# Reassignment of PSUM banks between the score-maximum pass and the expert layer in a software-pipelined attention and mixture-of-experts kernel

A Trainium2 kernel in raw Bass, reviewed for correctness before it was run.

## The reference

~~~python
import numpy as np
import jax
import jax.numpy as jnp
def _softmax(x, axis=-1):
    return jax.nn.softmax(x, axis=axis)
def _gelu(x):
    return jax.nn.gelu(x, approximate=True)
def _silu(x):
    return jax.nn.silu(x)
def _sigmoid(x):
    return jax.nn.sigmoid(x)
def _layernorm(x, axis=-1, eps=1e-05):
    m = jnp.mean(x, axis=axis, keepdims=True)
    v = jnp.var(x, axis=axis, keepdims=True)
    return (x - m) / jnp.sqrt(v + eps)
def _scatter_add(tgt, idx, src, axis=0):
    return tgt.at[idx].add(src)
def _segment_sum(src, seg, n):
    return jax.ops.segment_sum(src, seg, n)
kernel_name = 'mk_flamingo_gated_d1_seqx_r8_15deea'
def setup_inputs(seed: int=0):
    np.random.seed(seed)
    _w = jnp.asarray
    def _rec_inputs():
        import jax
        import jax.numpy as jnp
        _rk = jax.random.key(seed)
        x = -0.0002928 + 1 * jax.random.normal(jax.random.fold_in(_rk, 1), (8, 256, 128), jnp.float32)
        _lenS = 256 - jax.random.randint(jax.random.fold_in(_rk, 7), (8,), 0, max(1, 256 // 4) + 1, jnp.int32)
        _lenS2 = 512 - jax.random.randint(jax.random.fold_in(_rk, 8), (8,), 0, max(1, 512 // 4) + 1, jnp.int32)
        _ctx_1024P = jax.random.normal(jax.random.fold_in(_rk, 11), (8, 16, 128), jnp.float32)
        _ctx_1024c = jax.random.dirichlet(jax.random.fold_in(_rk, 511), 0.3 * jnp.ones((16,), jnp.float32), (8, 512))
        _ctx_1024t = jnp.einsum('bsk,bkd->bsd', _ctx_1024c, _ctx_1024P)
        _ctx_1024t = _ctx_1024t * jax.lax.rsqrt(jnp.mean(jnp.square(_ctx_1024t)) + 1e-12) * 0.953939
        ctx_1024 = -1.39393e-06 + 0.999914 * (_ctx_1024t + 0.3 * jax.random.normal(jax.random.fold_in(_rk, 611), (8, 512, 128), jnp.float32))
        _validS = jnp.arange(256)[None, :] < _lenS[:, None]
        _validS2 = jnp.arange(512)[None, :] < _lenS2[:, None]
        _causal = jnp.tril(jnp.ones((256, 256), dtype=bool))
        mask_BxSxS2_bf0 = jnp.logical_not(jnp.ones((8, 256, 512), dtype=bool))
        _g = jax.random.normal(jax.random.fold_in(_rk, 9001), (2, 1), jnp.float32)
        _g = jnp.sign(_g) * jnp.maximum(jnp.abs(_g), 1.0) + (_g == 0) * 1.0
        g_xattn = _g[0]
        g_ffn = _g[1]
        return (x, ctx_1024, mask_BxSxS2_bf0, g_xattn, g_ffn)
    x, ctx_1024, mask_BxSxS2_bf0, g_xattn, g_ffn = _rec_inputs()
    def _L0_xattn_setup():
        import jax, jax.numpy as jnp
        import numpy as np
        D_MODEL = 128
        NUM_HEADS = 16
        D_K = D_MODEL // NUM_HEADS
        def _split_heads(x):
            B, S, _ = x.shape
            return x.reshape(B, S, NUM_HEADS, D_K).transpose(0, 2, 1, 3)
        key = jax.random.key(seed)
        ks = jax.random.split(key, 8)
        B, S = (2, 256)
        scale = 1.0 / np.sqrt(D_MODEL)
        return {'query': jax.random.normal(ks[0], (B, S, D_MODEL), jnp.float32), 'key': jax.random.normal(ks[1], (B, S, D_MODEL), jnp.float32), 'value': jax.random.normal(ks[2], (B, S, D_MODEL), jnp.float32), 'mask': jnp.zeros((B, S, S), dtype=bool), 'W_Q': jax.random.normal(ks[3], (D_MODEL, D_MODEL), jnp.float32) * scale, 'W_K': jax.random.normal(ks[4], (D_MODEL, D_MODEL), jnp.float32) * scale, 'W_V': jax.random.normal(ks[5], (D_MODEL, D_MODEL), jnp.float32) * scale, 'W_O': jax.random.normal(ks[6], (D_MODEL, D_MODEL), jnp.float32) * scale}
    _L0_xattn_all = _L0_xattn_setup()
    _L0_xattn_in = {k: v for k, v in _L0_xattn_all.items() if k in ('W_Q', 'W_K', 'W_V', 'W_O')}
    del _L0_xattn_all
    def _L0_ffn_setup():
        import jax, jax.numpy as jnp
        import numpy as np
        NUM_EXPERTS = 8
        TOP_K = 2
        key = jax.random.key(seed)
        ks = jax.random.split(key, 6)
        B, S, D, H, E = (4, 128, 128, 256, NUM_EXPERTS)
        x = jax.random.normal(ks[0], (B, S, D), dtype=jnp.float32)
        Wg = jax.random.normal(ks[1], (D, E), dtype=jnp.float32) * 0.02
        W1 = jax.random.normal(ks[2], (E, D, H), dtype=jnp.float32) * 0.02
        b1 = jax.random.normal(ks[3], (E, H), dtype=jnp.float32) * 0.02
        W2 = jax.random.normal(ks[4], (E, H, D), dtype=jnp.float32) * 0.02
        b2 = jax.random.normal(ks[5], (E, D), dtype=jnp.float32) * 0.02
        return {'x': x, 'Wg': Wg, 'W1': W1, 'b1': b1, 'W2': W2, 'b2': b2}
    _L0_ffn_all = _L0_ffn_setup()
    _L0_ffn_in = {k: v for k, v in _L0_ffn_all.items() if k in ('Wg', 'W1', 'b1', 'W2', 'b2')}
    del _L0_ffn_all
    return {'x': x, 'ctx_1024': ctx_1024, 'mask_BxSxS2_bf0': mask_BxSxS2_bf0, 'g_xattn': g_xattn, 'g_ffn': g_ffn, 'L0_xattn_W_Q': _L0_xattn_in['W_Q'], 'L0_xattn_W_K': _L0_xattn_in['W_K'], 'L0_xattn_W_V': _L0_xattn_in['W_V'], 'L0_xattn_W_O': _L0_xattn_in['W_O'], 'L0_ffn_Wg': _L0_ffn_in['Wg'], 'L0_ffn_W1': _L0_ffn_in['W1'], 'L0_ffn_b1': _L0_ffn_in['b1'], 'L0_ffn_W2': _L0_ffn_in['W2'], 'L0_ffn_b2': _L0_ffn_in['b2']}
def reference(x, ctx_1024, mask_BxSxS2_bf0, g_xattn, g_ffn, L0_xattn_W_Q, L0_xattn_W_K, L0_xattn_W_V, L0_xattn_W_O, L0_ffn_Wg, L0_ffn_W1, L0_ffn_b1, L0_ffn_W2, L0_ffn_b2):
    import jax
    import jax.numpy as jnp
    def _L0_xattn_ref(query, key, value, mask, W_Q, W_K, W_V, W_O):
        import jax, jax.numpy as jnp
        import numpy as np
        D_MODEL = 128
        NUM_HEADS = 16
        D_K = D_MODEL // NUM_HEADS
        def _split_heads(x):
            B, S, _ = x.shape
            return x.reshape(B, S, NUM_HEADS, D_K).transpose(0, 2, 1, 3)
        Q = _split_heads(jnp.einsum('bsd,ed->bse', query, W_Q))
        K = _split_heads(jnp.einsum('bsd,ed->bse', key, W_K))
        V = _split_heads(jnp.einsum('bsd,ed->bse', value, W_V))
        scores = jnp.einsum('bhqd,bhkd->bhqk', Q, K) / jnp.sqrt(jnp.float32(D_K))
        m = mask[:, None, :, :]
        scores = jnp.where(m, -jnp.inf, scores)
        attn = jax.nn.softmax(scores, axis=-1)
        attn = jnp.where(jnp.isnan(attn), 0.0, attn)
        out = jnp.einsum('bhqk,bhkd->bhqd', attn, V)
        B, H, S, _ = out.shape
        out = out.transpose(0, 2, 1, 3).reshape(B, S, D_MODEL)
        return jnp.einsum('bsd,ed->bse', out, W_O)
    def _L0_ffn_ref(x, Wg, W1, b1, W2, b2):
        import jax, jax.numpy as jnp
        import numpy as np
        NUM_EXPERTS = 8
        TOP_K = 2
        B, S, D = x.shape
        E, _, H = W1.shape
        OUT = W2.shape[2]
        xm = x.reshape(-1, D)
        logits = xm @ Wg
        probs = jax.nn.softmax(logits, axis=-1)
        topk_p, topk_i = jax.lax.top_k(probs, TOP_K)
        flat_e = topk_i.reshape(-1)
        flat_p = topk_p.reshape(-1)
        order = jnp.argsort(flat_e)
        tok_idx = order // TOP_K
        e_sorted = flat_e[order]
        p_sorted = flat_p[order]
        xs = xm[tok_idx]
        y = jnp.zeros((xs.shape[0], OUT), dtype=xs.dtype)
        for e in range(E):
            h = jax.nn.relu(xs @ W1[e] + b1[e])
            ye = h @ W2[e] + b2[e]
            m = (e_sorted == e)[:, None].astype(xs.dtype)
            y = y + m * ye
        y = y * p_sorted[:, None]
        out = jnp.zeros((B * S, OUT), dtype=y.dtype).at[tok_idx].add(y)
        return out.reshape(B, S, OUT)
    x = x + jnp.tanh(g_xattn[0]) * _L0_xattn_ref(_layernorm(x, axis=-1), ctx_1024, ctx_1024, mask_BxSxS2_bf0, L0_xattn_W_Q, L0_xattn_W_K, L0_xattn_W_V, L0_xattn_W_O)
    x = x + jnp.tanh(g_ffn[0]) * _L0_ffn_ref(_layernorm(x, axis=-1), L0_ffn_Wg, L0_ffn_W1, L0_ffn_b1, L0_ffn_W2, L0_ffn_b2)
    return x
_drawn_inputs = setup_inputs
def setup_inputs(seed=0):
    import zlib
    import numpy as np
    out = dict(_drawn_inputs(seed))
    spreads = {}
    factors = {'L0_ffn_Wg': 5.845,
     'L0_ffn_W1': 6.698,
     'L0_ffn_b1': 8.0,
     'L0_ffn_W2': 5.54,
     'L0_ffn_b2': 8.0}
    for name, (base, spread) in spreads.items():
        noise = np.random.default_rng([zlib.crc32(name.encode()), seed]).standard_normal(out[name].shape)
        drawn = base * np.exp(spread * noise) if base else spread * noise
        out[name] = jnp.asarray(drawn.astype(out[name].dtype))
    for name, factor in factors.items():
        out[name] = (out[name] * factor).astype(out[name].dtype)
    return out
~~~

## The kernel before

This version passed the check below.

Parts that the change does not touch are left out, as marked.

~~~python
from contextlib import ExitStack
import concourse.bass as bass
from concourse import mybir
F32 = mybir.dt.float32
BF16 = mybir.dt.bfloat16
U8 = mybir.dt.uint8
U32 = mybir.dt.uint32
I32 = mybir.dt.int32
ALU = mybir.AluOpType
ACT = mybir.ActivationFunctionType
AX_X = mybir.AxisListType.X
P = 128
B = 8
S = 256
S2 = 512
D = 128
H = 16
DK = D // H
QT = S // P
KC = S2 // P
PAIRS = H // 2
E = 8
HC = 2
VW = 32
UNITS = 2 * PAIRS
GROUPS = 4
SCALE = 1.0 / float(DK) ** 0.5
EPS = 1e-5
MASKED = -1e30
TWO_ONES = 1.0 + 0x3F80 * 2.0 ** -23
LOWEST = -1e29
Q_RUNS = [(0, 3, 1), (0, 2, 1), (0, 1, 1)]
K_RUNS = [(0, 1, 3), (1, 1, 2), (2, 1, 1)]
TERMS = 6
QK_ROWS = TERMS * DK
M_ROWS = 2
SCRATCH_DMAS = 2 * len(Q_RUNS)
STACK_DMAS = 2 * 2
MAX_DMAS = 2
HALF = PAIRS // 2
MX_UNITS = [(i, qt) for i in range(PAIRS) for qt in range(QT)]
HIDDEN_SLOTS = {11 + 2 * x: x for x in range(3)}
LATER_HIDDEN_SLOTS = {2 * x - 5: x for x in range(3, E)}
OUT_SLOTS = {14: 0}
LATER_OUT_SLOTS = {2 * x - 2: x for x in range(1, E)}
ADD_SLOTS = {4 * p + 1: p for p in range(E // 2)}
ROUTE_STEPS = 9
class Batch:
    def __init__(self, r, off):
        self.n = 2 * r + off
        self.turn = r + off // 2
        self.par = off % 2
        self.first = isinstance(self.n, int) and self.n == 0
        self.early = isinstance(self.n, int) and self.n < 2
    def tiles(self):
# ... lines 56 to 63 left out
def later_steps(engine, step):
    def at(r, off):
        return tuple(Batch(r, off + k) if not isinstance(r, int) or 0 <= off + k < B else None for k in (2, 1, 0, -1, -2))
    for s in (-1, 0, 1):
        step(*at(0, s))
# ... lines 69 to 73 left out
def build(nc, x, ctxT, mask, gates, wqT, wkT, wvT, woT, wg, w1, b1, w2, b2, eye, out):
    with ExitStack() as stack:
        def sb(name, shape, dt):
            return stack.enter_context(nc.sbuf_tensor(name, shape, dt))
        def sem(name):
            return stack.enter_context(nc.semaphore(name))
# ... lines 80 to 120 left out
        den = sb("den", [P, 16], F32)
        rden = sb("rden", [P, 16], F32)
        att_n = sb("att_n", [P, QT, D], F32)
        att_nT = sb("att_nT", [P, S], F32)
        h_sb = sb("h_sb", [P, 4, HC, S], F32)
        acc = [sb(f"acc{p}", [P, QT, D], F32) for p in range(2)]
        logit_top = sb("logit_top", [P, QT, 8], F32)
        logit_d = sb("logit_d", [P, QT, E], F32)
        expert_e = sb("expert_e", [P, QT, E], F32)
        expert_sum = sb("expert_sum", [P, QT], F32)
        expert_inv = sb("expert_inv", [P, QT], F32)
        expert_p = sb("expert_p", [P, QT, E], F32)
        top_p = sb("top_p", [P, QT, 8], F32)
        top_i = sb("top_i", [P, QT, 8], U32)
        top_f = sb("top_f", [P, QT, 2], F32)
        is_top = sb("is_top", [P, 2, QT, E], F32)
        chosen = sb("chosen", [P, QT, E], F32)
        expert_no = sb("expert_no", [P, QT, E], F32)
        route_w = [sb(f"route_w{p}", [P, QT, E], F32) for p in range(2)]
        route_wT = sb("route_wT", [E, S], F32)
        any_col = sb("any_col", [P, 1], F32)
        any_row = sb("any_row", [1, 1], F32)
        any_flag = sb("any_flag", [1, 1], I32)
        bank = [stack.enter_context(nc.psum_tensor(f"bank{i}", [P, 512], F32)) for i in range(4, 8)]
        st_bank = stack.enter_context(nc.psum_tensor("st_bank", [P, 2, 512], F32))
        mx_bank = stack.enter_context(nc.psum_tensor("mx_bank", [P, 2, 512], F32))
        av_bank, h_bank, y_bank, misc = bank
        k_scratch = nc.dram_tensor("k_scratch", [2, 2, TERMS * DK, PAIRS, S2], BF16, kind="Internal").ap()
        q_scratch = nc.dram_tensor("q_scratch", [2, 2, TERMS * DK, PAIRS, S], BF16, kind="Internal").ap()
        max_scratch = nc.dram_tensor("max_scratch", [2, 2, M_ROWS * 2 * HALF, S], BF16, kind="Internal").ap()
        x_in = sem("x_in")
        x_rest_in = sem("x_rest_in")
        w_in = sem("w_in")
        mask_in = sem("mask_in")
        ffn_in = sem("ffn_in")
        batch_mask_in = [sem(f"batch_mask_in{p}") for p in range(2)]
        ctx_in = [sem(f"ctx_in{p}") for p in range(2)]
        max_scratch_out = sem("max_scratch_out")
        q_scratch_out = sem("q_scratch_out")
        k_scratch_out = sem("k_scratch_out")
        stack_in = [[sem(f"stack_in{p}_{half}") for half in range(2)] for p in range(2)]
        neg_max_in = [[sem(f"neg_max_in{p}_{half}") for half in range(2)] for p in range(2)]
        out_done = sem("out_done")
        stack_ones = sem("stack_ones")
        v_filled = sem("v_filled")
        numbers_set = sem("numbers_set")
        eye_b_set = sem("eye_b_set")
        half_set = sem("half_set")
        gates_set = sem("gates_set")
        any_col_set = sem("any_col_set")
# ... lines 171 to 189 left out
        mx_mm = sem("mx_mm")
        mx_read = sem("mx_read")
        neg_max_step = sem("neg_max_step")
        neg_max_mm = sem("neg_max_mm")
# ... lines 194 to 224 left out
        out_ready = sem("out_ready")
        block = stack.enter_context(nc.Block())
        @block.sync
        def _(sp):
            x_tiles = x.rearrange("b (t p) d -> p (b t) d", p=P)
            mask_tiles = mask.rearrange("b (t p) k -> p (b t) k", p=P)
            def load_ctx(n):
                if not n.early:
                    hold(sp, v_mm, count(n, 1, -1))
                sp.dma_start(ctx_sb[n.par][:, :], ctxT[bass.ds(n.n, 1)].rearrange("b d k -> d (b k)")
                             ).then_inc(ctx_in[n.par], 16)
            def load_mask(n):
                if not n.early:
                    hold(sp, maskb_ready, count(n, 1, -1))
                sp.dma_start(mask_sb[n.par][:, :, :], mask_tiles[:, n.tiles(), :]).then_inc(batch_mask_in[n.par], 16)
# ... lines 240 to 247 left out
            def write_scratch(p):
                for parts, scratch, _, runs, high, low, written in jobs:
                    hold(sp, high, count(p, 1, 1))
                    hold(sp, low, count(p, 2, 2))
                    if not p.early:
                        hold(sp, stack_in[p.par][1], 16 * STACK_DMAS * p.turn)
                    for j in range(2):
# ... lines 255 to 263 left out
            def read_stacks(p, half):
                if p.early:
                    sp.wait_ge(stack_ones, 2)
                else:
                    hold(sp, st_mm, count(p, 2 * UNITS, -4 * UNITS + UNITS * (half + 1)))
                pairs = slice(half * HALF, (half + 1) * HALF)
                for _, scratch, rows, _, _, _, written in jobs:
# ... lines 271 to 274 left out
            def max_rows(a, half):
                hold(sp, neg_maxT_ready, count(a, 2, half + 1))
                if not a.early:
                    hold(sp, neg_max_in[a.par][half], 16 * MAX_DMAS * a.turn)
                sp.dma_start(max_scratch[a.par, half], neg_maxT[:, :]).then_inc(max_scratch_out, 16)
# ... lines 280 to 312 left out
        def _(gp):
# ... lines 314 to 323 left out
            def low_parts(a, parts, rest, rest_ready, low_ready, written):
                gp.wait_ge(rest_ready, count(a, 1, 1))
                if not a.first:
                    hold(gp, written, count(a, 16 * SCRATCH_DMAS, 0))
                gp.tensor_scalar(parts[:, 1, :], rest[:, :], 1.0, 1.0, ALU.mult, ALU.mult).then_inc(low_ready, 1)
# ... lines 329 to 333 left out
            def mask_bias(a):
                if not a.early:
                    gp.wait_ge(st_mm, count(a, 2 * UNITS, -2 * UNITS))
                hold(gp, batch_mask_in[a.par], 16 * (a.turn + 1))
                gp.tensor_scalar(maskb[a.par][:, :, :], mask_sb[a.par][:, :, :], MASKED, 1.0, ALU.mult, ALU.mult
                                 ).then_inc(maskb_ready, 1)
            def step(p, a, b, c, d):
                if p:
                    rstd(p, ln1_step, rstd1, rstd1_ready)
                if p and p.first:
                    constants()
                if a:
# ... lines 346 to 355 left out
        def _(pe):
            def transpose_x(p, b):
                pe.wait_ge(xn_ready, count(p, 1, 1))
                if p.first:
                    pe.wait_ge(w_in, 64)
                if b:
                    pe.wait_ge(neg_maxT_ready, count(b, 2, 2))
                for t in range(QT):
                    mm = pe.transpose(misc[:, t * P:(t + 1) * P], xn[:, t, :], eye_f[:, :])
                mm.then_inc(xnT_mm, 1)
            def project_q(p):
                pe.wait_ge(xnT_ready, count(p, 1, 1))
                pe.matmul(misc[:, 0:S], wq_sb[:, :], xnT[:, :], start=True, stop=True).then_inc(q_mm, 1)
            def project_k(p, c):
                pe.wait_ge(ctx_in[p.par], 16 * (p.turn + 1))
                pe.wait_ge(q_rest_ready, count(p, 1, 1))
                if c:
                    pe.wait_ge(att_n_ready, count(c, 2, 2))
                pe.matmul(misc[:, :], wk_sb[:, :], ctx_sb[p.par][:, :], start=True, stop=True).then_inc(k_mm, 1)
            def project_v(a, p, c):
                if c:
                    pe.wait_ge(att_nT_ready, count(c, 1, 1))
                elif p:
                    pe.wait_ge(k_rest_ready, count(p, 1, 1))
                for ch in range(KC):
                    mm = pe.matmul(misc[:, ch * P:(ch + 1) * P], ctx_sb[a.par][:, ch * P:(ch + 1) * P], wv_sb[:, :],
                                   start=True, stop=True)
                mm.then_inc(v_mm, 1)
            def max_scores(a, v, masked, spare):
                i, qt = MX_UNITS[v]
                if v % (UNITS // 2) == 0:
                    pe.wait_ge(stack_in[a.par][v // (UNITS // 2)], 16 * STACK_DMAS * (a.turn + 1))
                if v == 0:
                    if masked:
                        pe.wait_ge(eye_b_set, 1)
                        pe.wait_ge(maskb_ready, count(a, 1, 1))
                target = st_bank if spare and v % 2 else mx_bank
                if spare:
                    if v >= 2:
                        pe.wait_ge(mx_read, count(a, UNITS, v - 1))
                else:
                    pe.wait_ge(mx_read, count(a, UNITS, v))
                for j in range(2):
                    r0 = 64 * j
                    mm = pe.matmul(target[:, j, :], q_stack[a.par][r0:r0 + QK_ROWS, i, qt * P:(qt + 1) * P],
                                   k_stack[a.par][r0:r0 + QK_ROWS, i, :], start=True, stop=not masked)
                if masked:
                    for j in range(2):
                        mm = pe.matmul(target[:, j, :], eye_b[:, :], maskb[a.par][:, qt, :], start=False, stop=True)
                mm.then_inc(mx_mm, 1)
            def transpose_max(n, half, c, d):
                pe.wait_ge(neg_max_step, count(n, 6, 3 * (half + 1)))
                if half == 0:
                    pe.wait_ge(eye_b_set, 1)
                    if c:
                        pe.wait_ge(x2_ready, count(c, 1, 1))
                    else:
                        pe.wait_ge(v_ready, count(n, 1, 1))
                elif d:
                    pe.wait_ge(acc_set, count(d, 1, 1))
                elif c:
                    pe.wait_ge(att_n_ready, count(c, 2, 1))
                out_t = misc[:, :].bitcast(BF16)
                for t in range(QT):
                    mm = pe.transpose(out_t[0:M_ROWS * 2 * HALF, t * P:(t + 1) * P],
                                      neg_max_parts[:, t, :, :].rearrange("p m h -> p (m h)"), eye_b[:, :])
                mm.then_inc(neg_max_mm, 1)
            def scores(b, u, masked):
                i, half = divmod(u, 2)
                if u % (UNITS // 2) == 0:
                    pe.wait_ge(neg_max_in[b.par][u // (UNITS // 2)], 16 * MAX_DMAS * (b.turn + 1))
                if b.first and u == 0:
                    pe.wait_ge(mx_read, UNITS)
                else:
                    pe.wait_ge(probs_ready, count(b, 2 * UNITS, 2 * u))
                for cc in range(2):
                    for j in range(2):
                        r0, ch = 64 * j, 2 * half + cc
                        rows = QK_ROWS + M_ROWS
                        mm = pe.matmul(st_bank[:, j, cc * S:(cc + 1) * S],
                                       k_stack[b.par][r0:r0 + rows, i, ch * P:(ch + 1) * P],
                                       q_stack[b.par][r0:r0 + rows, i, :], start=True, stop=True, skip_group_check=masked)
                        if masked:
                            for t in range(QT):
                                mm = pe.matmul(st_bank[:, j, cc * S + t * P:cc * S + (t + 1) * P],
                                               maskb[b.par][:, t, ch * P:(ch + 1) * P], eye_b[:, :],
                                               start=False, stop=True, skip_group_check=True)
                        if cc == 1:
                            mm.then_inc(st_mm, 1)
            def values(b, g, ch):
                if ch == 0:
                    pe.wait_ge(probs_ready, count(b, 2 * UNITS, 8 * (g + 1)))
                    if g == 0:
                        pe.wait_ge(v_ready, count(b, 1, 1))
                    if g % 2 == 0 and not (b.first and g == 0):
                        pe.wait_ge(att_ready, count(b, 2, g // 2))
                for jj in range(4):
                    unit = 2 * (jj // 2) + ch // 2
                    cc = ch % 2
                    mm = pe.matmul(av_bank[VW * jj:VW * (jj + 1), (g % 2) * S:(g % 2 + 1) * S],
                                   v_sb[b.par][:, ch, 4 * g + jj, :],
                                   probs[:, g % 2, unit, jj % 2, cc * S:(cc + 1) * S],
# ... lines 458 to 460 left out
            def transpose_heads(n, hh, p, a, b, c, d):
                pe.wait_ge(att_ready, count(n, 2, hh + 1))
                if hh == 1:
# ... lines 464 to 467 left out
                    elif d:
                        pe.wait_ge(acc_set, count(d, 1, 1))
                else:
                    if c:
                        pe.wait_ge(logits_read, count(c, 1, 1))
                    elif a:
                        pe.wait_ge(neg_maxT_ready, count(a, 2, 1))
                for t in range(QT):
                    for gl in range(2):
                        k = 2 * t + gl
                        mm = pe.transpose(misc[:, k * P:(k + 1) * P], att_sb[:, gl, t * P:(t + 1) * P], eye_f[:, :])
                mm.then_inc(attT_mm, 1)
            def transpose_normed(c, p):
# ... lines 481 to 483 left out
                for t in range(QT):
                    mm = pe.transpose(misc[:, t * P:(t + 1) * P], att_n[:, t, :], eye_f[:, :])
                mm.then_inc(att_nT_mm, 1)
            def project_out(c, a):
                pe.wait_ge(att_nT_ready, count(c, 1, 1))
                if c.first:
                    pe.wait_ge(ffn_in, 16 * 7)
                if a:
                    pe.wait_ge(v_ready, count(a, 1, 1))
                for t in range(QT):
                    mm = pe.matmul(misc[:, t * P:(t + 1) * P], att_nT[:, t * P:(t + 1) * P], wo_sb[:, :],
                                   start=True, stop=True)
                mm.then_inc(proj_mm, 1)
            def transpose_x2(c, a):
# ... lines 498 to 500 left out
                for t in range(QT):
                    mm = pe.transpose(misc[:, t * P:(t + 1) * P], xn2[:, t, :], eye_f[:, :])
                mm.then_inc(xn2T_mm, 1)
            def gate(c):
                pe.wait_ge(xn2T_ready, count(c, 1, 1))
                for t in range(QT):
                    mm = pe.matmul(misc[:, t * E:(t + 1) * E], xn2T[c.par][:, t * P:(t + 1) * P], wg_sb[:, :],
                                   start=True, stop=True)
                mm.then_inc(logits_mm, 1)
            def transpose_route(c, b):
                pe.wait_ge(route_ready, count(c, 1, 1))
                if b:
                    pe.wait_ge(att_n_ready, count(b, 2, 1))
                for t in range(QT):
                    mm = pe.transpose(misc[0:E, t * P:(t + 1) * P], route_w[c.par][:, t, :], eye_f[:, :])
                mm.then_inc(routeT_mm, 1)
            def bias2(c):
                pe.wait_ge(routeT_ready, count(c, 1, 1))
                for t in range(QT):
                    mm = pe.matmul(misc[:, t * P:(t + 1) * P], route_wT[:, t * P:(t + 1) * P], b2_sb[:, :],
                                   start=True, stop=True)
                mm.then_inc(b2_mm, 1)
            def hidden(n, x_, spare):
                if x_ == 0:
                    pe.wait_ge(xn2T_ready, count(n, 1, 1))
                if spare:
                    bank_x = mx_bank[:, x_ % 2, :]
                    pe.wait_ge(mx_read, B * UNITS)
                    pe.wait_ge(h_ready, count(n, 2 * E, 2 * x_ - 2))
                else:
                    bank_x = h_bank[:, :]
                    if not (n.first and x_ == 0):
                        pe.wait_ge(h_ready, count(n, 2 * E, 2 * x_))
                for ch in range(HC):
                    mm = pe.matmul(bank_x[:, ch * S:(ch + 1) * S], w1_sb[:, x_, ch * P:(ch + 1) * P],
                                   xn2T[n.par][:, :], start=True, stop=True)
                mm.then_inc(h_mm, 1)
            def expert_out(n, x_):
                pe.wait_ge(h_ready, count(n, 2 * E, 2 * x_ + 2))
                el = x_ % 2
                if el == 0 and not (n.first and x_ == 0):
                    pe.wait_ge(acc_step, count(n, 2 * E, 2 * x_))
                for t in range(QT):
                    k = 2 * el + t
                    for ch in range(HC):
                        mm = pe.matmul(y_bank[:, k * P:(k + 1) * P], h_sb[:, x_ % 4, ch, t * P:(t + 1) * P],
                                       w2_sb[:, x_, ch, :], start=(ch == 0), stop=(ch == HC - 1))
                mm.then_inc(y_mm, 1)
            def step_of(masked):
                def step(p, a, b, c, d):
                    for slot in range(UNITS):
                        if b:
                            scores(b, slot, masked)
                        if a:
                            max_scores(a, slot, masked, spare=not b)
                        if slot < 4 and c:
                            values(c, 3, slot)
                        if slot >= 4 and b:
                            values(b, slot // 4 - 1, slot % 4)
                        if c and slot in HIDDEN_SLOTS:
                            hidden(c, HIDDEN_SLOTS[slot], spare=not a)
                        if d and slot in LATER_HIDDEN_SLOTS:
                            hidden(d, LATER_HIDDEN_SLOTS[slot], spare=not a)
                        if c and slot in OUT_SLOTS:
                            expert_out(c, OUT_SLOTS[slot])
                        if d and slot in LATER_OUT_SLOTS:
                            expert_out(d, LATER_OUT_SLOTS[slot])
                        if b and slot == 0:
                            transpose_max(b, 1, c, d)
                        if p and slot == 1:
                            transpose_x(p, b)
                        if p and slot == 3:
                            project_q(p)
                        if c and slot == 4:
                            transpose_heads(c, 1, p, a, b, None, d)
                        if p and slot == 5:
                            project_k(p, c)
                        if c and slot == 6:
# ... lines 579 to 598 left out
            pe.wait_ge(k_rest_ready, 1)
            pe.transpose(misc[0:1, 0:P], any_col[:, :], eye_f[:, :]).then_inc(any_mm, 1)
            pe.wait_ge(any_flag_set, 1)
            any_masked = pe.value_load(any_flag[0:1, 0:1])
# ... lines 603 to 607 left out
        def _(act):
            act.wait_ge(ffn_in, 16)
            act.activation(gate_t[:, :], gates_sb[:, :], ACT.Tanh).then_inc(gates_set, 1)
            def copy_xnT(a):
                act.wait_ge(xnT_mm, count(a, 1, 1))
                act.copy(xnT[:, :], misc[:, 0:S]).then_inc(xnT_ready, 1)
            def high_part(a, mm, written, parts, width, ready):
                act.wait_ge(mm, count(a, 1, 1))
                if not a.first:
                    act.wait_ge(written, count(a, 16 * SCRATCH_DMAS, 0))
                act.copy(parts[:, 0, :], misc[:, 0:width]).then_inc(ready, 1)
            def copy_v(a):
                act.wait_ge(v_mm, count(a, 1, 1))
                if a.first:
                    act.wait_ge(v_filled, 4)
                if not a.early:
                    act.wait_ge(av_mm, count(a, 4, -4))
                act.copy(v_sb[a.par][:, :, :, 0:DK].rearrange("p c h d -> p (c h) d"),
                         misc[:, :].rearrange("p (c d) -> p c d", d=DK)).then_inc(v_ready, 1)
            def exps(b, u):
                g = u // 4
                for j in range(2):
                    act.wait_ge(st_mm, count(b, 2 * UNITS, 2 * u + j + 1))
                    if j == 0 and u % 4 == 0 and not (b.first and g < 2):
                        act.wait_ge(av_mm, count(b, 4, g - 1))
                    act.activation(probs[:, g % 2, u % 4, j, :], st_bank[:, j, :], ACT.Exp, scale=SCALE
                                   ).then_inc(probs_ready, 1)
            def copy_heads(b, hh):
                act.wait_ge(av_mm, count(b, 4, 2 * hh + 2))
                if not (b.first and hh == 0):
                    act.wait_ge(attT_mm, count(b, 2, hh))
                act.copy(att_sb[:, :, :].rearrange("p g s -> p (g s)"), av_bank[:, :]).then_inc(att_ready, 1)
            def copy_normed(c):
                act.wait_ge(att_nT_mm, count(c, 1, 1))
                act.copy(att_nT[:, :], misc[:, 0:S]).then_inc(att_nT_ready, 1)
            def copy_x2T(c):
                act.wait_ge(xn2T_mm, count(c, 1, 1))
                act.copy(xn2T[c.par][:, :], misc[:, 0:S]).then_inc(xn2T_ready, 1)
            def route_exp(c):
                act.wait_ge(logits_read, count(c, 1, 1))
                act.activation(expert_e[:, :, :], logit_d[:, :, :], ACT.Exp).then_inc(expert_e_ready, 1)
            def copy_routeT(c):
                act.wait_ge(routeT_mm, count(c, 1, 1))
                act.copy(route_wT[:, :], misc[0:E, 0:S]).then_inc(routeT_ready, 1)
            def set_acc(c):
                act.wait_ge(b2_mm, count(c, 1, 1))
                act.copy(acc[c.par][:, :, :].rearrange("p t d -> p (t d)"), misc[:, 0:S]).then_inc(acc_set, 1)
            def relu(n, x_, spare):
                bank_x = mx_bank[:, x_ % 2, :] if spare else h_bank[:, :]
                if not (n.first and x_ < 4):
                    act.wait_ge(y_mm, count(n, E, x_ - 3))
                act.wait_ge(h_mm, count(n, E, x_ + 1))
                for ch in range(HC):
                    act.activation(h_sb[:, x_ % 4, ch, :], bank_x[:, ch * S:(ch + 1) * S], ACT.Relu,
                                   bias=b1_sb[:, x_, ch:ch + 1]).then_inc(h_ready, 1)
            def step(p, a, b, c, d):
                for slot in range(UNITS):
                    if b:
                        exps(b, slot)
                    if c and slot == 3:
                        copy_heads(c, 1)
                    if b and slot == 11:
                        copy_heads(b, 0)
                    if c and slot in HIDDEN_SLOTS:
                        relu(c, HIDDEN_SLOTS[slot], spare=not a)
                    if d and slot in LATER_HIDDEN_SLOTS:
                        relu(d, LATER_HIDDEN_SLOTS[slot], spare=not a)
                    if p and slot == 1:
                        copy_xnT(p)
                    if p and slot == 3:
                        high_part(p, q_mm, q_scratch_out, q_parts, S, q1_ready)
                    if p and slot == 5:
# ... lines 680 to 696 left out
        def _(dve):
            def statistics(n, step_sem):
                for t in range(QT):
                    dve.bn_stats(ln_stats[:, t, :], x_all[:, bass.ds(2 * n.n + t, 1), :].rearrange("p t d -> p (t d)")
                                 ).then_inc(step_sem, 1)
                hold(dve, step_sem, count(n, 5, 2))
                for t in range(QT):
                    dve.bn_aggr(ln_mv[:, t, :], ln_stats[:, t, :]).then_inc(step_sem, 1)
                dve.wait_ge(step_sem, count(n, 5, 4))
                dve.tensor_scalar(var_eps[:, :], ln_mv[:, :, 1], EPS, None, ALU.add).then_inc(step_sem, 1)
            def layernorm(n, rstd_ready, rstd, dst, dst_free, ready):
                dve.wait_ge(rstd_ready, count(n, 1, 1))
                if not n.first:
                    dve.wait_ge(dst_free, count(n, 1, 0))
                for t in range(QT):
                    ln = dve.tensor_scalar(dst[:, t, :], x_all[:, bass.ds(2 * n.n + t, 1), :].rearrange("p t d -> p (t d)"),
                                           ln_mv[:, t, 0:1], rstd[:, t:t + 1], ALU.subtract, ALU.mult)
                ln.then_inc(ready, 1)
            def rest(a, high, parts, dst, width, low, ready):
                dve.wait_ge(high, count(a, 1, 1))
                if not a.first:
                    dve.wait_ge(low, count(a, 2, 0))
                dve.tensor_tensor(dst[:, :], misc[:, 0:width], parts[:, 0, :], ALU.subtract).then_inc(ready, 1)
            def reduce_max(a, v, spare):
                i, qt = MX_UNITS[v]
                source = st_bank if spare and v % 2 else mx_bank
                dve.wait_ge(mx_mm, count(a, UNITS, v + 1))
                dve.tensor_reduce(row_max[:, qt, :, i], source[:, :, :], AX_X, ALU.max).then_inc(mx_read, 1)
            def negate_max(a, half):
                dve.wait_ge(mx_read, count(a, UNITS, UNITS // 2 * (half + 1)))
                pairs = slice(half * HALF, (half + 1) * HALF)
                dve.tensor_scalar(neg_max[:, :, :, :], row_max[:, :, :, pairs], LOWEST, -1.0, ALU.max, ALU.mult
                                  ).then_inc(neg_max_step, 1)
                dve.wait_ge(neg_max_step, count(a, 6, 3 * half + 1))
                if not (a.first and half == 0):
                    dve.wait_ge(neg_max_mm, count(a, 2, half))
                src = neg_max[:, :, :, :].rearrange("p t j i -> p t (j i)")
                dve.tensor_copy(neg_max_parts[:, :, 0, :], src).then_inc(neg_max_step, 1)
                dve.wait_ge(neg_max_step, count(a, 6, 3 * half + 2))
                dve.tensor_tensor(neg_max_parts[:, :, 1, :], src, neg_max_parts[:, :, 0, :], ALU.subtract
                                  ).then_inc(neg_max_step, 1)
            def copy_maxT(n, half):
                dve.wait_ge(neg_max_mm, count(n, 2, half + 1))
                if not (n.first and half == 0):
                    dve.wait_ge(max_scratch_out, count(n, 32, 16 * half))
                dve.tensor_copy(neg_maxT[:, :], misc[:, :].bitcast(BF16)[0:M_ROWS * 2 * HALF, 0:S]
                                ).then_inc(neg_maxT_ready, 1)
            def normalise(b, hh):
                dve.wait_ge(attT_mm, count(b, 2, hh + 1))
                heads = misc[:, :].rearrange("p (k w) -> p k w", w=VW)
                dve.tensor_scalar(den[:, :], heads[:, :, DK], 1e-30, None, ALU.max).then_inc(den_step, 1)
                dve.wait_ge(den_step, count(b, 4, 2 * hh + 1))
                dve.reciprocal(rden[:, :], den[:, :]).then_inc(den_step, 1)
                dve.wait_ge(den_step, count(b, 4, 2 * hh + 2))
                if hh == 0 and not b.first:
                    dve.wait_ge(att_nT_mm, count(b, 1, 0))
                half = H // 2
                dve.tensor_tensor(
                    att_n[:, :, hh * 64:(hh + 1) * 64].rearrange("p t (h d) -> p t h d", d=DK),
                    misc[:, :].rearrange("p (t h w) -> p t h w", t=QT, h=half)[:, :, :, 0:DK],
                    rden[:, :].rearrange("p (t h) -> p t h", t=QT).unsqueeze(3).to_broadcast([P, QT, half, DK]),
                    ALU.mult).then_inc(att_n_ready, 1)
            def residual(c):
                dve.wait_ge(proj_mm, count(c, 1, 1))
                if c.first:
                    dve.wait_ge(gates_set, 1)
                xt = x_all[:, c.tiles(), :]
                dve.scalar_tensor_tensor(out=xt, in0=misc[:, 0:S].rearrange("p (t d) -> p t d", t=QT),
                                         scalar=gate_t[:, 0:1], in1=xt, op0=ALU.mult, op1=ALU.add).then_inc(x2_ready, 1)
                hold(dve, x2_ready, count(c, 1, 1))
            def logits(c):
                hold(dve, logits_mm, count(c, 1, 1))
                lg = misc[:, 0:QT * E].rearrange("p (t e) -> p t e", t=QT)
                for t in range(QT):
                    dve.max(logit_top[:, t, :], lg[:, t, :]).then_inc(logits_step, 1)
# ... lines 772 to 807 left out
            def add_experts(c, p):
                dve.wait_ge(y_mm, count(c, E, 2 * p + 2))
                for el in range(2):
                    x_ = 2 * p + el
                    if x_ == 0:
                        dve.wait_ge(acc_set, count(c, 1, 1))
                        dve.wait_ge(route_ready, count(c, 1, 1))
                    else:
                        dve.wait_ge(acc_step, count(c, 2 * E, 2 * x_))
                    for t in range(QT):
                        k = 2 * el + t
                        dve.scalar_tensor_tensor(out=acc[c.par][:, t, :], in0=y_bank[:, k * P:(k + 1) * P],
                                                 scalar=route_w[c.par][:, t, x_:x_ + 1], in1=acc[c.par][:, t, :],
                                                 op0=ALU.mult, op1=ALU.add).then_inc(acc_step, 1)
            def finish(d):
                dve.wait_ge(acc_step, count(d, 2 * E, 2 * E))
                xt = x_all[:, d.tiles(), :]
                dve.scalar_tensor_tensor(out=xt, in0=acc[d.par][:, :, :], scalar=gate_t[:, 1:2], in1=xt,
                                         op0=ALU.mult, op1=ALU.add).then_inc(out_ready, 1)
            def step(p, a, b, c, d):
                for slot in range(UNITS):
                    if p and slot == 0:
                        statistics(p, ln1_step)
                    if p and slot == 1:
                        layernorm(p, rstd1_ready, rstd1, xn, xnT_mm, xn_ready)
                    if p and p.first and slot == 1:
                        for q in range(2):
                            dve.memset(v_sb[q][:, :, :, :], 0.0).then_inc(v_filled, 1)
                        dve.wait_ge(v_filled, 2)
                        for q in range(2):
                            dve.memset(v_sb[q][:, :, :, DK:DK + 1], 1.0).then_inc(v_filled, 1)
                    if a:
                        reduce_max(a, slot, spare=not b)
                    if b and slot == 0:
                        copy_maxT(b, 1)
                    if d and slot in ADD_SLOTS:
                        add_experts(d, ADD_SLOTS[slot])
                    if p and slot == 3:
                        rest(p, q1_ready, q_parts, q_rest, S, q_low_ready, q_rest_ready)
                    if c and slot == 4:
                        normalise(c, 1)
                    if p and slot == 5:
                        rest(p, k1_ready, k_parts, k_rest, S2, k_low_ready, k_rest_ready)
                    if a and slot == 7:
                        negate_max(a, 0)
                    if c and slot == 8:
                        residual(c)
                        statistics(c, ln2_step)
                    if a and slot == 9:
                        copy_maxT(a, 0)
                    if c and slot == 9:
                        layernorm(c, rstd2_ready, rstd2, xn2, xn2T_mm, xn2_ready)
                    if c and slot == 11:
                        logits(c)
                    if b and slot == 12:
                        normalise(b, 0)
# ... lines 864 to 876 left out
            dve.wait_ge(any_mm, 1)
            dve.tensor_reduce(any_row[:, :], misc[0:1, 0:P], AX_X, ALU.max).then_inc(any_row_set, 1)
            dve.wait_ge(any_row_set, 1)
            dve.tensor_scalar(any_flag[:, :], any_row[:, :], 1.0, None, ALU.min).then_inc(any_flag_set, 1)
# ... lines 881 to 883 left out
def kernel(x, ctx_1024, mask_BxSxS2_bf0, g_xattn, g_ffn, L0_xattn_W_Q, L0_xattn_W_K, L0_xattn_W_V, L0_xattn_W_O,
# ... lines 885 to 908 left out
    args = {name: nc.dram_tensor(f"in_{name}", a.shape, mybir.dt.from_np(a.dtype), kind="ExternalInput").ap()
            for name, a in arrays.items()}
    result = nc.dram_tensor("out_0", (B, S, D), F32, kind="ExternalOutput").ap()
# ... lines 912 to 915 left out
~~~

## The change

The max-score pass can alternate between two double banks while nothing else needs the second pair. Previously it borrowed `st_bank`, so this was possible only in the one step before scores start. The change merges the expert layer's `h_bank` and `y_bank` into a double bank `ffn_bank` and lends that instead. The borrowing now lasts until the first expert work (`spare=not c`), so two batches get double-buffered maxima. The first batch's scores no longer wait for its maxima to leave `st_bank`.

~~~diff
--- before.py
+++ after.py
@@ -140,12 +140,14 @@
         route_wT = sb("route_wT", [E, S], F32)
         any_col = sb("any_col", [P, 1], F32)
         any_row = sb("any_row", [1, 1], F32)
         any_flag = sb("any_flag", [1, 1], I32)
-        bank = [stack.enter_context(nc.psum_tensor(f"bank{i}", [P, 512], F32)) for i in range(4, 8)]
+        bank = [stack.enter_context(nc.psum_tensor(f"bank{i}", [P, 512], F32)) for i in (4, 7)]
         st_bank = stack.enter_context(nc.psum_tensor("st_bank", [P, 2, 512], F32))
         mx_bank = stack.enter_context(nc.psum_tensor("mx_bank", [P, 2, 512], F32))
-        av_bank, h_bank, y_bank, misc = bank
+        ffn_bank = stack.enter_context(nc.psum_tensor("ffn_bank", [P, 2, 512], F32))
+        av_bank, misc = bank
+        h_bank, y_bank = ffn_bank[:, 0, :], ffn_bank[:, 1, :]
         k_scratch = nc.dram_tensor("k_scratch", [2, 2, TERMS * DK, PAIRS, S2], BF16, kind="Internal").ap()
         q_scratch = nc.dram_tensor("q_scratch", [2, 2, TERMS * DK, PAIRS, S], BF16, kind="Internal").ap()
         max_scratch = nc.dram_tensor("max_scratch", [2, 2, M_ROWS * 2 * HALF, S], BF16, kind="Internal").ap()
         x_in = sem("x_in")
@@ -388,11 +390,11 @@
                 if v == 0:
                     if masked:
                         pe.wait_ge(eye_b_set, 1)
                         pe.wait_ge(maskb_ready, count(a, 1, 1))
-                target = st_bank if spare and v % 2 else mx_bank
+                target = ffn_bank if spare and v % 2 else mx_bank
                 if spare:
-                    if v >= 2:
+                    if not (a.first and v < 2):
                         pe.wait_ge(mx_read, count(a, UNITS, v - 1))
                 else:
                     pe.wait_ge(mx_read, count(a, UNITS, v))
                 for j in range(2):
@@ -423,11 +425,9 @@
             def scores(b, u, masked):
                 i, half = divmod(u, 2)
                 if u % (UNITS // 2) == 0:
                     pe.wait_ge(neg_max_in[b.par][u // (UNITS // 2)], 16 * MAX_DMAS * (b.turn + 1))
-                if b.first and u == 0:
-                    pe.wait_ge(mx_read, UNITS)
-                else:
+                if not (b.first and u == 0):
                     pe.wait_ge(probs_ready, count(b, 2 * UNITS, 2 * u))
                 for cc in range(2):
                     for j in range(2):
                         r0, ch = 64 * j, 2 * half + cc
@@ -527,9 +527,9 @@
                     bank_x = mx_bank[:, x_ % 2, :]
                     pe.wait_ge(mx_read, B * UNITS)
                     pe.wait_ge(h_ready, count(n, 2 * E, 2 * x_ - 2))
                 else:
-                    bank_x = h_bank[:, :]
+                    bank_x = h_bank
                     if not (n.first and x_ == 0):
                         pe.wait_ge(h_ready, count(n, 2 * E, 2 * x_))
                 for ch in range(HC):
                     mm = pe.matmul(bank_x[:, ch * S:(ch + 1) * S], w1_sb[:, x_, ch * P:(ch + 1) * P],
@@ -551,9 +551,9 @@
                     for slot in range(UNITS):
                         if b:
                             scores(b, slot, masked)
                         if a:
-                            max_scores(a, slot, masked, spare=not b)
+                            max_scores(a, slot, masked, spare=not c)
                         if slot < 4 and c:
                             values(c, 3, slot)
                         if slot >= 4 and b:
                             values(b, slot // 4 - 1, slot % 4)
@@ -652,9 +652,9 @@
             def set_acc(c):
                 act.wait_ge(b2_mm, count(c, 1, 1))
                 act.copy(acc[c.par][:, :, :].rearrange("p t d -> p (t d)"), misc[:, 0:S]).then_inc(acc_set, 1)
             def relu(n, x_, spare):
-                bank_x = mx_bank[:, x_ % 2, :] if spare else h_bank[:, :]
+                bank_x = mx_bank[:, x_ % 2, :] if spare else h_bank
                 if not (n.first and x_ < 4):
                     act.wait_ge(y_mm, count(n, E, x_ - 3))
                 act.wait_ge(h_mm, count(n, E, x_ + 1))
                 for ch in range(HC):
@@ -718,9 +718,9 @@
                     dve.wait_ge(low, count(a, 2, 0))
                 dve.tensor_tensor(dst[:, :], misc[:, 0:width], parts[:, 0, :], ALU.subtract).then_inc(ready, 1)
             def reduce_max(a, v, spare):
                 i, qt = MX_UNITS[v]
-                source = st_bank if spare and v % 2 else mx_bank
+                source = ffn_bank if spare and v % 2 else mx_bank
                 dve.wait_ge(mx_mm, count(a, UNITS, v + 1))
                 dve.tensor_reduce(row_max[:, qt, :, i], source[:, :, :], AX_X, ALU.max).then_inc(mx_read, 1)
             def negate_max(a, half):
                 dve.wait_ge(mx_read, count(a, UNITS, UNITS // 2 * (half + 1)))
@@ -836,9 +836,9 @@
                         dve.wait_ge(v_filled, 2)
                         for q in range(2):
                             dve.memset(v_sb[q][:, :, :, DK:DK + 1], 1.0).then_inc(v_filled, 1)
                     if a:
-                        reduce_max(a, slot, spare=not b)
+                        reduce_max(a, slot, spare=not c)
                     if b and slot == 0:
                         copy_maxT(b, 1)
                     if d and slot in ADD_SLOTS:
                         add_experts(d, ADD_SLOTS[slot])
~~~

## The check

The check is the build for the chip, then a run in the instruction-level simulator with its race detector on. The run must end, and the outputs must be finite and agree with the reference within bounds. The ways it can end:

A. it passes
B. a data race: two accesses to the same memory (SBUF, PSUM or DRAM) that nothing orders, a PSUM bank conflict among them
C. a semaphore race: a wait that different increments can meet, or an increment or clear that is not ordered with a wait and can change what the wait sees
D. deadlock or hang: instructions wait on each other for ever, whether the build finds the cycle, the simulator stops, or the run times out
E. NaN or inf turns up in an output or on the way
F. wrong values: finite, but they differ from the reference by more than the check allows
G. a read of memory that was never written or still holds another tile's data, or an access out of bounds
H. the build refuses the kernel: no space, an operand or instruction that the hardware rules do not allow, or a check of the builder such as low-precision accumulation
I. the chip stops the program with an error

## The review, before the run

**Which steps change.** `at` yields p, a, b, c, d as batches s+2 to s-2. With `spare=not c`, the borrowing covers s=-1 (a=0) and s=0 (a=1, b=0). From s=1, c exists for as long as a does, so runtime-loop steps are never spare. PE and DVE both pass `spare=not c`, so `target` and `source` pick the same bank for each unit.

**ffn_bank between maxima units (PE writes, DVE reads).** The PE wait is `mx_read >= count(a, UNITS, v - 1)`, skipped only for batch 0 with v < 2.
- Batch 0, v=2 waits for 1, so unit 0 has left `mx_bank`.
- Batch 1, v=0 waits for 15. The last `mx_bank` user was batch 0, v=14, whose read is the 15th increment.
- Batch 1, v=1 waits for 16. The last `ffn_bank` user was batch 0, v=15.
- Batch 1, v=2 waits for 17, the read of its own v=0.

The changed guard is needed: the old `if v >= 2` would have left batch 1's first two units unguarded.

**Return to single buffering.** At s=1, a=2 is not spare, and v=0 waits for 32, so every batch 1 read from either bank is done.

**ffn_bank passing to the expert layer.** This place deserves the least trust. `hidden(c=0, 0)` at s=1 slot 11 has no direct wait on `mx_read`, and `if not (n.first and x_ == 0)` skips its wait on `h_ready`. `expert_out(0, 0)` at slot 14 is likewise unguarded on `acc_step`. The last maxima read of `ffn_bank` is batch 1, v=15, which is increment 32 of `mx_read`. PE already waited for 32 in `max_scores(2, 0)` at slot 0 of the same step, ahead in its program order. Both handovers are ordered. No later maxima return to `ffn_bank`.

**st_bank.** Only `scores` writes it and only `exps` reads it now. Dropping `pe.wait_ge(mx_read, UNITS)` leaves the first write with no earlier user to wait for. Later units still wait on `probs_ready`.

**Orderings the stricter waits might have carried.** At s=0 PE may run one unit further ahead, so the shared `misc` bank needs checking.
- `transpose_max(0, 1)` waits for `neg_max_step` 6; DVE's earlier `copy_maxT(0, 0)` precedes that increment in its order.
- `transpose_x` waits for `neg_maxT_ready`, and `project_q` for `xnT_ready`.
- `project_k` waits for `q_rest_ready`, and `project_v` for `k_rest_ready`.
- `transpose_max(1, 0)` waits for `v_ready`, and `transpose_heads(0, 0)` for `neg_maxT_ready`.

Each reuse has its own wait, and none depends on the `mx_read` throttle. `row_max` stays within DVE. Stack reuse still rests on `st_mm`.

**Deadlock.** Every altered wait is equal or weaker than before, and no increment was removed. `mx_read` still rises 16 per batch, to 128, so `hidden`'s spare wait on `B * UNITS` is met. No new cycle can form.

**Tail steps.** At s=7 to 9, `hidden` and `relu` use `mx_bank` halves under `spare=not a`, which is unchanged and consistent between PE and ACT.

**Space and operands.** Two single banks and three double ones make eight, the same total. The Trainium skill's PSUM page gives eight 2 KiB banks per partition. Each `ffn_bank[:, j, :]` is 512 fp32, one whole bank, so `start=True` in one half cannot clear the other's bits. `h_bank` and `y_bank` are now access patterns that are sliced again, as `mx_bank[:, x_ % 2, :]` already was. The partition step is still one row. The dropped `[:, :]` in `hidden` and `relu` is harmless.

**Bank conflicts.** h and y traffic stays in different physical banks, as before. Maxima alternate between disjoint pairs, and ACT reads `st_bank`.

**Uninitialised reads and numerics.** Both halves of `target` are fully written before `mx_mm` rises, in masked and unmasked forms. The arithmetic is unchanged.

Chances: A 94%, B 2.5%, C 0.5%, D 0.8%, E 0.2%, F 0.8%, G 0.4%, H 0.7%, I 0.1%.
Forecast: A.

## The result

The version passed the check.

## An earlier try

An earlier version of this change failed with a data race:

~~~text
PsumBankConflict: PSUM bank conflict (core 0): PE WRITE(mx_bank) and the earlier DVE READ(mx_bank) both use PSUM bank 4, partitions 0-31, and nothing orders them: the earlier instruction is DVE instruction #44 and engine PE is only synchronized with DVE instructions through #43. Two engines may not access one 2048-byte PSUM bank within the same 32-partition quadrant at the same time, reads included and whether or not their bytes overlap (here partitions 0-127 on DVE and 0-127 on PE): the bank is one single-ported RAM per partition and the hardware does not arbitrate. On trn2 the NEFF runs to completion and NRT reports TRAINIUM_NC_ERROR_TYPE_PSUM_COLLISION (NRT_EXEC_COMPLETED_WITH_ERR, code 1004), a colliding read can return corrupted data and a colliding Activation or DVE write is mostly dropped; measured for every pairing of a PE write, an Activation read or write and a DVE read or write in one block, clean across quadrants and across banks. Order the two with a semaphore wait, or put them on different banks. (neuron-cc's scheduler fences such pairs, in a pass concourse does not run; Tile serializes the accesses to each PSUM bank.)
[cut]
~~~

From that version to this one:

~~~diff
--- before.py
+++ after.py
@@ -387,19 +387,19 @@
                 i, qt = MX_UNITS[v]
                 if v % (UNITS // 2) == 0:
                     pe.wait_ge(stack_in[a.par][v // (UNITS // 2)], 16 * STACK_DMAS * (a.turn + 1))
                 if v == 0:
                     if masked:
                         pe.wait_ge(eye_b_set, 1)
                         pe.wait_ge(maskb_ready, count(a, 1, 1))
                 target = ffn_bank if spare and v % 2 else mx_bank
                 if spare:
-                    if v >= 2:
+                    if not (a.first and v < 2):
                         pe.wait_ge(mx_read, count(a, UNITS, v - 1))
                 else:
                     pe.wait_ge(mx_read, count(a, UNITS, v))
                 for j in range(2):
                     r0 = 64 * j
                     mm = pe.matmul(target[:, j, :], q_stack[a.par][r0:r0 + QK_ROWS, i, qt * P:(qt + 1) * P],
                                    k_stack[a.par][r0:r0 + QK_ROWS, i, :], start=True, stop=not masked)
                 if masked:
                     for j in range(2):
~~~

## Which parts matter

Each of these was run through the same check:

- the change without its part at lines 392 to 394 (from `target = st_bank if spare and v % 2 else mx_bank`) of the kernel before: read memory that it had not written, or went out of bounds ("RuntimeError: Attempt to read data for psum tensor ffn_bank (id: 5) accessed memory that's uninitialized")
- the change without its part at lines 427 to 531 (from `if b.first and u == 0:`) of the kernel before: passed the check

## Why

**Maxima units, batch to batch.** PE writes `mx_bank` and `ffn_bank` in turn and DVE's `reduce_max` reads them. The order comes from `pe.wait_ge(mx_read, count(a, UNITS, v - 1))`, which runs under `if not (a.first and v < 2)`. With `spare=not c`, borrowing covers batches 0 and 1. For batch 1 the first two waits are 15 and 16. Batch 0's last read of `mx_bank` is unit 14, the 15th increment. Its last read of `ffn_bank` is unit 15, the 16th.

The earlier try had `if v >= 2:` there, with the rest of the change the same, and it failed. The detector reported a PE write of `mx_bank` against an earlier unordered DVE read of `mx_bank`. By the count, the fitting pair is batch 1's unit 0 and batch 0's unit 14. Before unit 0, PE's last `mx_read` wait was for 14, at batch 0's unit 15. The message names the bank but not the units, so that pairing is inferred.

**Why the old guard used to be enough.** In the kernel before, only batch 0 borrowed a bank. Batch 1's unit 0 waited for 16 in the non-spare arm. `scores` also had `pe.wait_ge(mx_read, UNITS)` for the first batch's unit 0. `scores(b, slot, masked)` stands before `max_scores` in the slot, so that wait covered all of batch 0's maxima. The change removes both covers, which leaves the new guard to do the ordering.

**The removed wait in `scores`.** It protected `st_bank` while odd units of batch 0 used that bank, which they no longer do. The run without the part at lines 427 to 531 keeps this wait and `h_bank[:, :]`, and it passed. The wait is therefore harmless with the new guard in place, and the final version shows it is not needed. The old guard together with the kept wait is not run.

**Both engines must choose the same bank.** PE's `target` and DVE's `source` both read `ffn_bank if spare and v % 2 else mx_bank`. In the run without the part from line 392, PE kept `st_bank` while DVE read `ffn_bank`. It stopped with "accessed memory that's uninitialized". The first odd unit of batch 0 suffices for that. This run also kept the old guard, but it says nothing about the guard.

**Handing `ffn_bank` to the expert layer.** The first `hidden` and the first `expert_out` skip the waits that guard reuse of their bank (`h_ready` and `acc_step`). The last borrowed read is batch 1's unit 15, increment 32. In the step where batch 0 becomes `c`, PE runs `max_scores` for batch 2 at slot 0, in the non-spare arm, and waits for 32. `hidden` follows at slot 11 and `expert_out` at slot 14 on the same engine. Keeping `spare` true for one more step would put batch 2's odd-unit maxima into `ffn_bank`, and `hidden` at slot 11 would write over unit 11's with no printed wait for DVE's read of them. That slip is not run.

**Accumulation and space.** Each `target[:, j, :]` is one whole bank of 512 fp32 values, opened with `start=True`. The two single and three double tensors make eight banks.

**Not settled.** No timing is shown, so any gain from borrowing over two batches is unmeasured. The drawn mask is all False, so as far as the printed lines show the masked step was probably not taken. It uses the same waits on `mx_read`, but its run is not shown. The definition of `count` is among the lines left out; the numbers here follow from how it is used.

## On a chip

The Trainium skill's page on PSUM says that two engines on one bank and quadrant at once are not arbitrated and end in a collision error; the pass shows these accesses ordered by semaphores on the path that ran. No chip run and no timing is shown, so the speed, and the masked path if the run did not take it, remain open.

## The review in hindsight

The forecast was right. The deciding step was the batch-to-batch count: "Batch 1, v=0 waits for 15. The last `mx_bank` user was batch 0, v=14, whose read is the 15th increment." The review also said that the old guard "would have left batch 1's first two units unguarded", and the earlier try failed with a PE and DVE conflict on `mx_bank` that fits.

One gap is real but did not affect the result. Under `st_bank`, the review treated the dropped `pe.wait_ge(mx_read, UNITS)` as protecting that bank only. Standing ahead of `max_scores` in slot 0, the same wait would also have ordered batch 1's first maxima after all of batch 0's. Its look at orderings carried by stricter waits covered `misc`, `row_max` and the stacks but not the maxima banks, so it did not say that the guard and the removed wait are coupled. It also did not note that the drawn mask is all False.

## What to carry to other kernels

When a special case for the first batch is widened to more batches, recount the guards that skip waits for the first few units: here "first units" had to become "first units of the first batch". When a wait is removed because its own buffer no longer needs it, list the other buffers that it ordered through the engine's program order. When a bank is lent to another pass, check that writer and reader choose it by the same condition, and find the wait that covers the last borrowed read before the owner's first write.
